# A change to a kernel

A Trainium2 kernel in raw Bass. Each change is traced through the code before it is run; then its result is given, and at the end why.

## The inputs

From the reference program:

~~~python
kernel_name = 'mk_gps_d1_gnn_r8_794c06'
~~~

The reference program's inputs, by name, type and shape:

~~~text
x: float32 [6250, 256]
src: int32 [100000]
dst: int32 [100000]
edge_attr_16: float32 [100000, 16]
edge_attr_4: float32 [100000, 4]
L0_gnn_W_n: float32 [256, 256]
L0_gnn_attn_l: float32 [8, 32, 4]
L0_gnn_attn_r: float32 [8, 32, 4]
L0_gnn_attn_m: float32 [8, 16, 4]
L0_mix_w_qkv: float32 [1536, 256]
L0_mix_w_out: float32 [256, 512]
L0_mix_b_out: float32 [256]
L0_ffn_router_w: float32 [8, 256]
L0_ffn_w1: float32 [8, 682, 256]
L0_ffn_w2: float32 [8, 256, 682]
L0_ffn_w3: float32 [8, 682, 256]
~~~

## The kernel

This version passes the check below. Parts that the changes do not touch are left out, as marked.

~~~python
from contextlib import ExitStack
import numpy as np
import concourse.bass as bass
from concourse import mybir
P = 128
F32 = mybir.dt.float32
I32 = mybir.dt.int32
ALU = mybir.AluOpType
ACT = mybir.ActivationFunctionType
AX = mybir.AxisListType
ds = bass.ds
NODES, DIM = 6250, 256
EDGES, EPRO, TYPES = 100000, 16, 4
GHEADS, GDIM = 8, 32
MHEADS, MDIM = 8, 64
INNER = MHEADS * MDIM
EXPERTS, HID = 8, 682
# ... lines 18 to 20 left out
NT = 2 * -(-NODES // (2 * P))
NP = NT * P
KC = DIM // P
ET = 7
GROUP = ET * P
NG = 4 * -(-EDGES // (4 * GROUP))
# ... lines 27 to 30 left out
HT = GHEADS * TYPES
ROW = DIM + HT
AGG = DIM + GHEADS
HC = 6
HW = -(-HID // HC)
HP = HC * HW
SENT = DIM + 2
BLK = 2 * P
CAP = NP + BLK
NBLK = 2 * -(-((2 * NODES + EXPERTS * (BLK - 1)) // BLK) // 2)
TRASH = float(1 << 20)
def build(nc, x, src, dst, dst_first, dst_last, dst_head, dst_tail, dst_before, dst_after, dst_cols, mask, epro,
# ... lines 43 to 48 left out
    with ExitStack() as ctx:
        ident = ctx.enter_context(nc.sbuf_tensor("ident", [P, P], F32))
        iota_row = ctx.enter_context(nc.sbuf_tensor("iota_row", [P, P], F32))
        iota_col = ctx.enter_context(nc.sbuf_tensor("iota_col", [P, 1], F32))
        zeros = ctx.enter_context(nc.sbuf_tensor("zeros", [P, 512], F32))
# ... lines 54 to 60 left out
def turns(eng, count, last=False):
    def run(body):
        body(0)
        with eng.Fori(1, count - last) as i:
            body(i)
        if last:
            body(count - 1)
    return run
def is_first(i):
    return isinstance(i, int) and i == 0
def tools(nc, ctx, tag):
    def sb(name, shape, dt=F32):
        return ctx.enter_context(nc.sbuf_tensor(f"{tag}_{name}", shape, dt))
    def ps(name):
        return ctx.enter_context(nc.psum_tensor(f"{tag}_{name}", [P, 512], F32))
    taken = []
    ctx.callback(lambda: (nc.clear_and_free_semaphores(taken), nc.all_engine_barrier()))
    def sem(name):
        taken.append(nc.alloc_semaphore(f"{tag}_{name}"))
        return taken[-1]
    passed = sem("passed")
    def hold(eng):
        eng.sem_inc(passed, 1)
    def sems(name, n=2):
        return [sem(f"{name}{j}") for j in range(n)]
    return sb, ps, sem, sems, hold
def constants(nc, ident, iota_row, iota_col, zeros, eps_col):
    with ExitStack() as ctx:
        sb, ps, sem, sems, hold = tools(nc, ctx, "const")
# ... lines 90 to 107 left out
def project_and_mix(nc, x, w_n, w_nT, attn_lr, w_kvT, w_q, w_oT, ident, eps_col, zeros, xnT_d, table, er_table, agg_d, mix):
    WID = DIM + 2 * HT
# ... lines 110 to 112 left out
    TURNS = NT // 2
    with ExitStack() as ctx:
        sb, ps, sem, sems, hold = tools(nc, ctx, "proj")
# ... lines 116 to 122 left out
        xT, proj = sb("xT", [P, 2, KC, P]), sb("proj", [P, 2, WID])
# ... lines 124 to 127 left out
        pT, pP, pdots = ps("T"), [ps("P0"), ps("P1")], ps("dots")
# ... lines 129 to 131 left out
        x_in, stats_ok, mv_ok, sd_ok, rs_ok, xn_ok, turned, xT_ok, projected, proj_ok, stored = (
            sems(n) for n in ("x_in", "stats", "mv", "sd", "rs", "xn", "turned", "xT", "projected", "proj_ok", "stored"))
# ... lines 134 to 139 left out
        def exists(i, b, d):
            return not isinstance(i, int) or 0 <= 2 * i + b + d < NT
# ... lines 142 to 177 left out
        def _(dve):
# ... lines 179 to 219 left out
            w3 = wkv[:, :, :].rearrange("p k (g d) -> p (k g) d", d=MDIM)
# ... lines 221 to 295 left out
        def _(pe):
            def turn_nodes(i, b):
                pe.wait_ge(xn_ok[b], i + 1)
                pe.wait_ge(xT_ok[1 - b], i + b)
                for k in range(KC):
                    last = pe.transpose(pT[:, (b * KC + k) * P:(b * KC + k + 1) * P], xn[:, b, k * P:(k + 1) * P], ident[:, :])
                last.then_inc(turned[b], 1)
            def project(i, b):
                pe.wait_ge(xT_ok[b], i + 1)
                pe.wait_ge(proj_ok[b], i)
                for k in range(KC):
                    last = pe.matmul(pP[b][:, 0:WID], xT[:, b, k, :], wcat[:, k, :], start=(k == 0), stop=(k == KC - 1))
                last.then_inc(projected[b], 1)
            def keys_and_values(i, b):
                pe.wait_ge(kn_ok[b], i)
                pe.wait_ge(vc_ok[b], i)
                for h in range(2):
                    for k in range(KC):
                        last = pe.matmul(pkv[b][h][:, :], xT[:, b, k, :], wkv[:, k, h * INNER:(h + 1) * INNER],
                                         start=(k == 0), stop=(k == KC - 1))
                last.then_inc(kv_ok[b], 1)
            def dots(i, b):
                pe.wait_ge(kn_ok[b], i + 1)
                pe.wait_ge(vc_ok[b], i + 1)
                for q in range(PAIRS):
                    last = pe.matmul(pdots[:, q * P:(q + 1) * P], vc[:, b, q * P:(q + 1) * P],
# ... lines 322 to 324 left out
            for m in range(KC):
                for k in range(KC):
                    last = pe.matmul(pP[0][:, m * 2 * HT:(m + 1) * 2 * HT], wn_T[:, k, m * P:(m + 1) * P],
# ... lines 328 to 353 left out
            for c in range(KC):
                for q in range(PAIRS):
                    last = pe.matmul(pP[c][:, 0:DIM], wq[:, q, c * P:(c + 1) * P], t1[:, q, :],
                                     start=(q == 0), stop=(q == PAIRS - 1))
                last.then_inc(m_done, 1)
def edges(nc, src, dst, dst_first, dst_last, dst_head, dst_tail, dst_before, dst_after, dst_cols, mask, epro, attn_m,
# ... lines 360 to 362 left out
    with ExitStack() as ctx:
        sb, ps, sem, sems, hold = tools(nc, ctx, "edge")
# ... lines 365 to 396 left out
        penx_ok, osum_ok, stored, carry_up = (sems(n) for n in ("penx", "osum", "stored", "carry_up"))
# ... lines 398 to 402 left out
        def after(i, b):
# ... lines 404 to 409 left out
        def _(sp):
# ... lines 411 to 436 left out
            def store(g, c, u):
# ... lines 438 to 440 left out
                sp.wait_ge(stored[1 - c], 16 * (u + c))
                hold(sp)
                sp.dma_start(agg_d[ds(w, P), :], osum[:, c, :]).then_inc(stored[c], 16)
# ... lines 444 to 454 left out
            for c in range(2):
                sp.wait_ge(stored[c], 16 * (NG // 2))
# ... lines 457 to 474 left out
        def _(dve):
# ... lines 476 to 516 left out
            def step(i, b, front, back):
# ... lines 518 to 533 left out
                if front:
                    mk = mask_all[:, ds(g, 1), :, :].rearrange("p o t (h y) -> p (o t) h y", h=1).to_broadcast([P, ET, H, TT])
                    dve.wait_ge(z_ok[c], u + 1)
                    dve.tensor_tensor(z4, z4, mk, ALU.mult).then_inc(zm_ok[c], 1)
# ... lines 538 to 548 left out
                if front:
                    dve.wait_ge(s_ok[c], u + 1)
                    dve.scalar_tensor_tensor(e[:, c, :], e[:, c, :], SLOPE, e[:, c, :], ALU.mult, ALU.max).then_inc(e_ok[c], 1)
                if back:
                    dve.wait_ge(m3_ok[cp], up + 1)
                    dve.tensor_tensor(q[:, cp, :], e[:, cp, :], m3[:, cp, :], ALU.subtract).then_inc(q_ok[cp], 1)
                    dve.tensor_tensor(fd[:, cp, :], pB[0:1, cp * 2 * H:cp * 2 * H + H], m_ht[4][0:1, :, 0], ALU.subtract).then_inc(fd_ok[cp], 1)
# ... lines 556 to 562 left out
                if back:
                    g4 = G[:, bp, :, 0:DIM].rearrange("p t (h d) -> p t h d", h=H)
                    dve.wait_ge(p_ok[bp], ip + 1)
                    dve.tensor_tensor(g4, g4, G[:, bp, :, DIM:AGG].rearrange("p t (h o) -> p t h o", o=1)
                                      .to_broadcast([P, ET, H, GDIM]), ALU.mult).then_inc(msg_ok[bp], 1)
# ... lines 568 to 589 left out
                if back:
# ... lines 591 to 594 left out
                    dve.tensor_tensor(cs[:, cp, 0:DIM].rearrange("p (h d) -> p h d", h=H), pC[0:1, 0:DIM].rearrange("p (h d) -> p h d", h=H),
                                      fac[:, cp, :].rearrange("p (h o) -> p h o", o=1).to_broadcast([1, H, GDIM]), ALU.mult).then_inc(cs_ok[cp], 1)
                    dve.tensor_tensor(cs[:, cp, DIM:AGG], pC[0:1, DIM:AGG], fac[:, cp, :], ALU.mult).then_inc(cs_ok[cp], 1)
# ... lines 598 to 603 left out
        def _(act):
# ... lines 605 to 612 left out
            def spread_penalties(i, b):
                g, c, u = place(i, b)
                act.wait_ge(b_ok[c], u)
                for k, a in enumerate((pen_prev, pen_next)):
                    act.activation(penx[:, c, k, :].rearrange("p (h t) -> p h t", h=H), a[:, ds(g, 1), :].to_broadcast([P, H, ET]),
                                   ACT.Copy).then_inc(penx_ok[c], 1)
            def keep_sums(i, b):
# ... lines 620 to 624 left out
                if not (is_first(i) and b < 2):
                    act.wait_ge(stored[c], 16 * u)
                act.activation(osum[:, c, :], pO[c][:, 0:AGG], ACT.Copy).then_inc(osum_ok[c], 1)
# ... lines 628 to 652 left out
        def _(pe):
            pe.wait_ge(ready, 1)
            pe.wait_ge(small_in, 48)
            def scores(i, b):
# ... lines 657 to 660 left out
                for t in range(ET):
                    last = pe.matmul(pR[c][:, t * HT:(t + 1) * HT], oht[:, c, t * P:(t + 1) * P], erw[:, c, :], start=True, stop=True)
                last.then_inc(r_done[c], 1)
# ... lines 664 to 719 left out
def edges_of_wide_groups(nc, widest, src_all, dst_i, dst_first, rel, span, mask_all, edge_pens, e0, features, erw, pens,
# ... lines 721 to 723 left out
    with ExitStack() as ctx:
        sb, ps, sem, sems, hold = tools(nc, ctx, "wide")
# ... lines 726 to 733 left out
        cleared, loaded, gathered, indexed, edge_scores, spread = (
            sem(n) for n in ("cleared", "loaded", "gathered", "indexed", "edge_scores", "spread"))
        scored, scanned, tails_up, chain_scanned, turned, turned_back, shifted, scaled, weighted, fac_ok, fd_ok = (
            sem(n) for n in ("scored", "scanned", "tails_up", "chain_scanned", "turned", "turned_back", "shifted", "scaled",
                             "weighted", "fac", "fd"))
        messages, carried_ok, oh_ok, moved, summed, kept_ok, last_up, stored, osum_ok = (
            sem(n) for n in ("messages", "carried", "oh", "moved", "summed", "kept", "last_up", "stored", "osum"))
# ... lines 741 to 746 left out
        def _(sp):
            def group(g):
# ... lines 749 to 755 left out
                def window(v, j):
                    sp.wait_ge(osum_ok, v + 1)
                    hold(sp)
                    sp.dma_start(agg_d[ds(w + j * P, P), :], osum[:, 0, :]).then_inc(stored, 16)
                    sp.wait_ge(stored, v * 16 + 16)
# ... lines 761 to 782 left out
        def _(dve):
            def group(g):
# ... lines 785 to 794 left out
                dve.tensor_tensor(z4, z4, mk, ALU.mult).then_inc(scored, 1)
# ... lines 796 to 798 left out
                dve.scalar_tensor_tensor(e[:, :], e[:, :], SLOPE, e[:, :], ALU.mult, ALU.max).then_inc(scored, 1)
# ... lines 800 to 815 left out
                dve.tensor_tensor(turn[:, 0, :], rb[:, 0, 0:P], pens[:, 0, 0, :], ALU.add).then_inc(turned, 1)
                dve.tensor_tensor(turn[:, 1, :], lb[:, 0, 1:P + 1], pens[:, 0, 1, :], ALU.add).then_inc(turned, 1)
# ... lines 818 to 828 left out
                dve.tensor_tensor(e[:, :], e[:, :], m[:, :], ALU.subtract).then_inc(shifted, 1)
                dve.tensor_tensor(fd[:, :], pB[0:1, 0:H], m[0:1, :].rearrange("p (h t) -> p h t", h=H)[:, :, 0],
                                  ALU.subtract).then_inc(fd_ok, 1)
                g4 = G[:, 0, :, 0:DIM].rearrange("p t (h d) -> p t h d", h=H)
                dve.wait_ge(weighted, g + 1)
                dve.tensor_tensor(g4, g4, G[:, 0, :, DIM:AGG].rearrange("p t (h o) -> p t h o", o=1)
                                  .to_broadcast([P, ET, H, GDIM]), ALU.mult).then_inc(messages, 1)
                dve.wait_ge(fac_ok, g + 1)
                dve.wait_ge(kept_ok, g * NWIN)
                dve.tensor_tensor(carried[:, 0:DIM].rearrange("p (h d) -> p h d", h=H), kept[:, 0:DIM].rearrange("p (h d) -> p h d", h=H),
                                  fac[:, :].rearrange("p (h o) -> p h o", o=1).to_broadcast([1, H, GDIM]), ALU.mult).then_inc(carried_ok, 1)
                dve.tensor_tensor(carried[:, DIM:AGG], kept[:, DIM:AGG], fac[:, :], ALU.mult).then_inc(carried_ok, 1)
                dve.wait_ge(carried_ok, 2 * g + 2)
                def window(v, j):
                    dve.wait_ge(oh_ok, 2 * v)
                    if isinstance(j, int):
                        dve.tensor_copy(distance[:, :], rel[:, ds(g, 1), :].rearrange("p o t -> p (o t)")).then_inc(moved, 1)
                        dve.tensor_tensor(to_last[:, :], span[:, ds(g, 1)], iota_col[:, :], ALU.subtract).then_inc(moved, 1)
# ... lines 847 to 872 left out
        def _(act):
            def group(g):
                for k, a in enumerate((pen_prev, pen_next)):
                    act.wait_ge(kept_ok, g * NWIN)
                    act.activation(penx[:, k, :].rearrange("p (h t) -> p h t", h=H), a[:, ds(g, 1), :].to_broadcast([P, H, ET]),
                                   ACT.Copy).then_inc(spread, 1)
# ... lines 879 to 883 left out
                def window(v, j):
                    act.wait_ge(summed, v + 1)
                    act.wait_ge(stored, v * 16)
                    act.activation(osum[:, 0, :], pO[:, 0:AGG], ACT.Copy).then_inc(osum_ok, 1)
# ... lines 888 to 892 left out
        def _(pe):
            def group(g):
# ... lines 895 to 902 left out
                pe.wait_ge(turned, 2 * g + 2)
# ... lines 904 to 924 left out
def feed_forward(nc, x, xnT_d, agg_d, mix, b_out, router, w1T, w3T, w2T, ident, eps_col, zeros, out):
    E = EXPERTS
    sent_d = nc.dram_tensor("rows_by_expert", [E * CAP + BLK, SENT], F32).ap()
    y_d = nc.dram_tensor("expert_outputs", [2 * NP, DIM], F32).ap()
    with ExitStack() as outer:
        counts = outer.enter_context(nc.sbuf_tensor("counts", [P, E], F32))
        x2 = outer.enter_context(nc.sbuf_tensor("x_after_mixing", [P, NT, DIM], F32))
        with ExitStack() as inner:
            xn = inner.enter_context(nc.sbuf_tensor("x_normalised", [P, NT, DIM], F32))
# ... lines 934 to 938 left out
def combine(nc, x, xnT_d, agg_d, mix, b_out, router, ident, eps_col, x2, xn_kept, logits):
    E, TURNS = EXPERTS, NT // 2
    with ExitStack() as ctx:
        sb, ps, sem, sems, hold = tools(nc, ctx, "comb")
        xt, ag, xT = sb("x", [P, 2, DIM]), sb("agg", [P, 2, AGG]), sb("xT", [P, 2, KC * P])
# ... lines 944 to 947 left out
        pm, pT, pl = [ps("m0"), ps("m1")], [ps("T0"), ps("T1")], [ps("l0"), ps("l1")]
        const_in, ones_ok = sem("const_in"), sem("ones")
        tile_in, mixed, turned, xT2_ok, routed, lg_ok, kept = (
            sems(n) for n in ("tile_in", "mixed", "turned", "xT2", "routed", "lg", "kept"))
        den_ok, rden_ok, gr_ok, xa_ok, x2_ok, stats_ok, mv_ok, sd_ok, rs_ok, xn_ok = (
            sems(n) for n in ("den", "rden", "gr", "xa", "x2", "stats", "mv", "sd", "rs", "xn"))
        def other(i, b, d):
            return i + (b + d) // 2, (b + d) % 2
        def exists(i, b, d):
            return not isinstance(i, int) or 0 <= 2 * i + b + d < NT
        block = ctx.enter_context(nc.Block())
        @block.sync
        def _(sp):
            def load(i, b):
# ... lines 962 to 967 left out
                sp.dma_start(xT[:, b, :], xnT_d[ds(t, 1), :, :].rearrange("o p n -> (o p) n")).then_inc(tile_in[b], 16)
# ... lines 969 to 976 left out
        def _(dve):
# ... lines 978 to 983 left out
            def graph_part(i, b):
                dve.wait_ge(rden_ok[b], i + 1)
                dve.tensor_tensor(gr[:, b, :].rearrange("p (h d) -> p h d", h=GHEADS), ag[:, b, 0:DIM].rearrange("p (h d) -> p h d", h=GHEADS),
                                  rden[:, b, :].rearrange("p (h o) -> p h o", o=1).to_broadcast([P, GHEADS, GDIM]), ALU.mult).then_inc(gr_ok[b], 1)
# ... lines 988 to 996 left out
            def _(i):
                for b in range(2):
                    following, more = other(i, b, 1), exists(i, b, 1)
# ... lines 1000 to 1013 left out
                    if more:
                        graph_part(*following)
                    dve.wait_ge(sd_ok[b], i + 1)
                    dve.reciprocal(rs[:, b:b + 1], sd[:, b:b + 1]).then_inc(rs_ok[b], 1)
                    if more:
                        add_graph_part(*following)
                    dve.wait_ge(rs_ok[b], i + 1)
                    dve.wait_ge(turned[b], i)
                    dve.wait_ge(kept[b], i)
                    dve.tensor_scalar(xn[:, b, :], x2_t, mv[:, b, 0:1], rs[:, b:b + 1], ALU.subtract, ALU.mult).then_inc(xn_ok[b], 1)
        @block.scalar
        def _(act):
            def keep_logits(i, b):
                act.wait_ge(routed[b], i + 1)
                act.activation(logits[:, ds(2 * i + b, 1), :].rearrange("p o e -> p (o e)"), pl[b][:, 0:E], ACT.Copy).then_inc(lg_ok[b], 1)
            @turns(act, TURNS)
            def _(i):
                for b in range(2):
                    act.wait_ge(mv_ok[b], i + 1)
                    act.activation(sd[:, b:b + 1], mv[:, b, 1:2], ACT.Sqrt, bias=eps_col[:, 0:1]).then_inc(sd_ok[b], 1)
                    if not (is_first(i) and b == 0):
                        keep_logits(*other(i, b, -1))
                    act.wait_ge(turned[b], i + 1)
                    act.wait_ge(routed[b], i)
                    act.activation(xT2[:, b, :], pT[b][:, 0:KC * P], ACT.Copy).then_inc(xT2_ok[b], 1)
                    act.activation(xn_kept[:, ds(2 * i + b, 1), :].rearrange("p o n -> p (o n)"), xn[:, b, :], ACT.Copy).then_inc(kept[b], 1)
            keep_logits(TURNS - 1, 1)
        @block.tensor
        def _(pe):
            def attention_part(i, b):
                pe.wait_ge(tile_in[b], 48 * i + 48)
                pe.wait_ge(x2_ok[b], i)
                for k in range(KC):
                    pe.matmul(pm[b][:, 0:DIM], xT[:, b, k * P:(k + 1) * P], mix[:, k, :], start=(k == 0), stop=False)
                pe.matmul(pm[b][:, 0:DIM], one_row[:, :], bias[:, :], start=False, stop=True).then_inc(mixed[b], 1)
            def turn_nodes(i, b):
                pe.wait_ge(xn_ok[b], i + 1)
                pe.wait_ge(xT2_ok[b], i)
                for k in range(KC):
                    last = pe.transpose(pT[b][:, k * P:(k + 1) * P], xn[:, b, k * P:(k + 1) * P], ident[:, :])
                last.then_inc(turned[b], 1)
            def expert_logits(i, b):
                pe.wait_ge(xT2_ok[b], i + 1)
                pe.wait_ge(lg_ok[b], i)
                for k in range(KC):
                    last = pe.matmul(pl[b][:, 0:E], xT2[:, b, k * P:(k + 1) * P], rw[:, k, :], start=(k == 0), stop=(k == KC - 1))
                last.then_inc(routed[b], 1)
# ... lines 1061 to 1063 left out
            @turns(pe, TURNS, last=True)
            def _(i):
                for b in range(2):
                    if exists(i, b, 1):
                        attention_part(*other(i, b, 1))
                    if exists(i, b, -1):
                        expert_logits(*other(i, b, -1))
                    turn_nodes(i, b)
            expert_logits(TURNS - 1, 1)
def route(nc, xn, logits, sent_d, counts):
    E, RB = EXPERTS, 5
    with ExitStack() as ctx:
        sb, ps, sem, sems, hold = tools(nc, ctx, "route")
        iota_i, node_i, code = sb("iota_i", [P, E], I32), sb("node_i", [P, NT], I32), sb("code", [P, NT, 2], I32)
# ... lines 1078 to 1084 left out
        top, gates, slot, slot_i = sb("top", [P, 2, NT]), sb("gates", [P, NT, 2]), sb("slot", [P, NT, 2]), sb("slot_i", [P, NT, 2], I32)
        before = [sb("before0", wide), sb("before1", wide)]
        rows, slot_now = sb("rows", [P, RB, 2, SENT]), sb("slot_now", [P, RB, 2], I32)
        p_rank, p_total = ps("rank"), ps("total")
        counted, tri, own, exponents_in, exponents, chosen_ok, ranked, slots_ok, counts_ok = (
            sem(n) for n in ("counted", "tri", "own", "exponents_in", "exponents", "chosen", "ranked", "slots_ok", "counts_ok"))
        rows_ok, sent = sems("rows", RB), sems("sent", RB)
# ... lines 1092 to 1097 left out
        def _(pool):
# ... lines 1099 to 1106 left out
            @turns(pool, NT // RB)
            def _(i):
                for b in range(RB):
                    pool.wait_ge(rows_ok[b], 4 * i + 4)
                    hold(pool)
                    for k in range(2):
                        pool.indirect_dma_start(sent_d, bass.IndirectOffsetOnAxis(slot_now[:, b, k:k + 1], 0), rows[:, b, k, :], None,
                                                bounds_check=E * CAP - 1, oob_is_err=False).then_inc(sent[b], 16)
# ... lines 1115 to 1117 left out
        def _(dve):
# ... lines 1119 to 1125 left out
            dve.tensor_tensor(work[:, :, :], logits[:, :, :], over_experts(tile_max[:, :]), ALU.subtract).then_inc(exponents_in, 1)
# ... lines 1127 to 1129 left out
            then(dve.tensor_scalar(region[:, :], iota_e[:, :], float(CAP), None, ALU.mult))
            then(dve.tensor_scalar(valid[:, :], node_f[:, :], float(NODES), None, ALU.is_lt))
            then(dve.tensor_scalar(past_all[:, :], valid[:, :], -TRASH, TRASH, ALU.mult, ALU.add))
# ... lines 1133 to 1135 left out
            then(dve.tensor_tensor(prob[:, :, :], equal[:, :, :], over_experts(first[:, :]), ALU.mult))
            for k in range(2):
                left = (prob, work)[k]
                then(dve.tensor_reduce(top[:, k, :], left[:, :, :], AX.X, ALU.max))
                then(dve.tensor_tensor(equal[:, :, :], left[:, :, :], over_experts(top[:, k, :]), ALU.is_equal))
                then(dve.scalar_tensor_tensor(index[:, :, :], equal[:, :, :], -float(E), over_nodes(iota_e[:, :]), ALU.mult, ALU.add))
                then(dve.tensor_reduce(first[:, :], index[:, :, :], AX.X, ALU.min))
                then(dve.tensor_tensor(chosen[:, k, :, :], index[:, :, :], over_experts(first[:, :]), ALU.is_equal))
                if k == 0:
                    then(dve.scalar_tensor_tensor(work[:, :, :], chosen[:, 0, :, :], -2.0, prob[:, :, :], ALU.mult, ALU.add))
            then(dve.tensor_tensor(equal[:, :, :], chosen[:, 0, :, :], chosen[:, 1, :, :], ALU.add))
            dve.tensor_tensor(chosen_of[:, :, :], equal[:, :, :], over_experts(valid[:, :]), ALU.mult).then_inc(chosen_ok, 1)
# ... lines 1148 to 1150 left out
            for k in range(2):
                then(dve.tensor_tensor(gates[:, :, k], top[:, k, :], first[:, :], ALU.mult))
# ... lines 1153 to 1162 left out
            for k in range(2):
                then(dve.tensor_tensor(equal[:, :, :], chosen[:, k, :, :], index[:, :, :], ALU.mult))
# ... lines 1165 to 1167 left out
            @turns(dve, NT // RB)
            def _(i):
                for b in range(RB):
                    t = ds(RB * i + b, 1)
                    dve.wait_ge(sent[b], 32 * i)
                    dve.tensor_copy(rows[:, b, :, DIM:DIM + 1].bitcast(I32), code[:, t, :].rearrange("p o (k n) -> p (o k) n", n=1)).then_inc(rows_ok[b], 1)
                    dve.tensor_copy(rows[:, b, :, DIM + 1:SENT], gates[:, t, :].rearrange("p o (k n) -> p (o k) n", n=1)).then_inc(rows_ok[b], 1)
                    dve.tensor_copy(slot_now[:, b, :], slot_i[:, t, :].rearrange("p o k -> p (o k)")).then_inc(rows_ok[b], 1)
        @block.scalar
        def _(act):
            act.wait_ge(exponents_in, 1)
            act.activation(equal[:, :, :], work[:, :, :], ACT.Exp).then_inc(exponents, 1)
            @turns(act, NT // RB)
            def _(i):
                for b in range(RB):
                    act.wait_ge(sent[b], 32 * i)
                    act.activation(rows[:, b, :, 0:DIM], xn[:, ds(RB * i + b, 1), :].to_broadcast([P, 2, DIM]), ACT.Copy).then_inc(rows_ok[b], 1)
        @block.tensor
        def _(pe):
            pe.wait_ge(counted, 5)
            pe.wait_ge(chosen_ok, 1)
            every = chosen_of[:, :, :].rearrange("p t e -> p (t e)")
            pe.matmul(p_total[:, 0:NT * E], ones[:, :], every, start=True, stop=True)
            pe.matmul(p_rank[:, 0:NT * E], upper[:, :], every, start=True, stop=True).then_inc(ranked, 1)
def experts(nc, sent_d, counts, w1T, w3T, w2T, ident, zeros, y_d):
# ... lines 1193 to 1201 stand in the diff
        more, nblk, ends = sb("more", [1, E, J]), sb("nblk", [1, E]), sb("ends", [1, E])
        blk_i, blk_f = sb("blk_i", [1, NBLK], I32), sb("blk_f", [1, NBLK])
        past, which, took, start = sb("past", [1, NBLK, E]), sb("which", [1, NBLK]), sb("took", [1, NBLK, E]), sb("start", [1, NBLK])
        row_f, row0, ex_f = sb("row_f", [1, NBLK]), sb("row0", [1, NBLK]), sb("ex_f", [1, NBLK])
# ... lines 1206 to 1215 stand in the diff
            pool.iota(cap_i[:, :], [[CAP, E]], base=0, channel_multiplier=0).then_inc(counted, 1)
            pool.iota(step_i[:, :], [[BLK, J]], base=0, channel_multiplier=0).then_inc(counted, 1)
            pool.iota(blk_i[:, :], [[1, NBLK]], base=0, channel_multiplier=0).then_inc(counted, 1)
            pool.iota(filler[:, :, DIM:DIM + 1].bitcast(I32), [[0, TB], [0, 1]], base=2 * NP, channel_multiplier=0).then_inc(counted, 1)
            @turns(pool, NBLK // 2)
            def _(i):
                for b in range(2):
# ... lines 1223 to 1229 stand in the diff
        @block.vector
        def _(dve):
            n = 0
            def then(ins, sem=own):
                nonlocal n
                n += 1
                ins.then_inc(own, 1)
                dve.wait_ge(own, n)
            dve.wait_ge(counted, 4)
            then(dve.memset(filler[:, :, 0:DIM], 0.0))
            then(dve.memset(filler[:, :, DIM + 1:SENT], 0.0))
            then(dve.tensor_copy(cap_f[:, :], cap_i[:, :]))
            then(dve.tensor_copy(step_f[:, :], step_i[:, :]))
            then(dve.tensor_copy(blk_f[:, :], blk_i[:, :]))
            then(dve.tensor_copy(fill_i[:, :], counts[0:1, :]))
            then(dve.tensor_tensor(cnt[:, :], counts[0:1, :], cap_f[:, :], ALU.subtract))
            then(dve.tensor_tensor(more[:, :, :], cnt[:, :].rearrange("p (e o) -> p e o", o=1).to_broadcast([1, E, J]),
                                   step_f[:, :].rearrange("p (o j) -> p o j", o=1).to_broadcast([1, E, J]), ALU.is_gt))
            then(dve.tensor_reduce(nblk[:, :], more[:, :, :], AX.X, ALU.add))
            then(dve.tensor_copy(ends[:, :], nblk[:, :]))
            for e in range(1, E):
                then(dve.tensor_tensor(ends[:, e:e + 1], ends[:, e:e + 1], ends[:, e - 1:e], ALU.add))
            then(dve.tensor_tensor(past[:, :, :], blk_f[:, :].rearrange("p (s o) -> p s o", o=1).to_broadcast([1, NBLK, E]),
                                   ends[:, :].rearrange("p (o e) -> p o e", o=1).to_broadcast([1, NBLK, E]), ALU.is_ge))
            then(dve.tensor_reduce(which[:, :], past[:, :, :], AX.X, ALU.add))
            then(dve.tensor_tensor(took[:, :, :], past[:, :, :], nblk[:, :].rearrange("p (o e) -> p o e", o=1).to_broadcast([1, NBLK, E]), ALU.mult))
            then(dve.tensor_reduce(start[:, :], took[:, :, :], AX.X, ALU.add))
            then(dve.tensor_tensor(row0[:, :], blk_f[:, :], start[:, :], ALU.subtract))
            then(dve.tensor_scalar(row0[:, :], row0[:, :], float(BLK), None, ALU.mult))
            then(dve.scalar_tensor_tensor(row_f[:, :], which[:, :], float(CAP), row0[:, :], ALU.mult, ALU.add))
# ... lines 1260 to 1280 stand in the diff
            for e in range(E):
                r0 = sp.value_load(fill_i[0:1, e:e + 1], min_val=0, max_val=E * CAP - BLK)
# ... lines 1283 to 1364 stand in the diff
    steps = [(W * j, W, P) for j in range(whole)]
    steps += [(r // P, 1, min(P, NODES - r)) for r in range(whole * W * P, NODES, P)]
    with ExitStack() as ctx:
        sb, ps, sem, sems, hold = tools(nc, ctx, "fin")
        B = 3
        yt, ys = sb("y", [P, B, W, 2, DIM]), sb("ys", [P, B, W, DIM])
        y_in, sum_ok, done, stored = (sems(n, B) for n in ("y_in", "sum", "done", "stored"))
        block = ctx.enter_context(nc.Block())
        @block.sync
        def _(sp):
            for j, (t, w, n) in enumerate(steps):
                b, u = j % B, j // B
                sp.wait_ge(sum_ok[b], u)
                sp.dma_start(yt[0:n, b, 0:w, :, :], y_d[2 * t * P:2 * (t * P + (w - 1) * P + n), :]
                             .rearrange("(w p k) d -> p w k d", w=w, k=2)).then_inc(y_in[b], 16)
        @block.vector
        def _(dve):
            for j, (t, w, n) in enumerate(steps):
                b, u = j % B, j // B
                dve.wait_ge(y_in[b], 16 * u + 16)
                dve.wait_ge(stored[b], 16 * u)
# ... lines 1386 to 1389 left out
        def _(act):
            for j, (t, w, n) in enumerate(steps):
                b, u = j % B, j // B
                act.wait_ge(done[b], u + 1)
                act.dma_start(out[t * P:t * P + (w - 1) * P + n, :].rearrange("(w p) d -> p w d", w=w), ys[0:n, b, 0:w, :]).then_inc(stored[b], 16)
            for b in range(B):
                act.wait_ge(stored[b], 16 * ((len(steps) + B - 1 - b) // B))
def kernel(**inputs):
# ... lines 1398 to 1406 left out
    before = np.concatenate([np.full(1, -1, dst.dtype), tail[:-1]])
    after = np.concatenate([head[1:], np.full(1, -1, dst.dtype)])
    chain = [rows(v.reshape(NG, P), NG + 2) for v in (head, tail, before, after)]
    first, last = rows(grouped[:, 0, 0], NG + 2)[None], rows(grouped[:, -1, -1], NG + 2)[None]
# ... lines 1411 to 1420 left out
    def hidden_columns(w):
        out = np.zeros((EXPERTS, DIM, HP), w.dtype)
        out[:, :, :HID] = w.transpose(0, 2, 1)
        return out
    w2T = np.zeros((EXPERTS, HP, DIM), np.float32)
    w2T[:, :HID] = a["L0_ffn_w2"].transpose(0, 2, 1)
    arrays = dict(
        x=rows(a["x"], NP), src=src.reshape(NG, P, ET).transpose(1, 0, 2), dst=grouped.transpose(1, 0, 2),
        dst_first=first, dst_last=last, dst_head=chain[0], dst_tail=chain[1], dst_before=chain[2], dst_after=chain[3],
# ... lines 1430 to 1432 left out
        w1T=hidden_columns(a["L0_ffn_w1"]), w3T=hidden_columns(a["L0_ffn_w3"]), w2T=w2T)
# ... lines 1434 to 1440 left out
~~~

## The check

Each version is built for the chip and then run in the instruction-level simulator with its race detector on. The run must end, and the outputs must be finite and agree with the reference within bounds. A version can fail by a data race, a semaphore race, a deadlock, NaN or inf, wrong values, a read of memory that it has not written, or a refusal by the build. The simulator fills memory that was never written with NaN and refuses most reads of bytes that still belong to an earlier tile.

## Change 1, to the kernel above

~~~diff
--- before.py
+++ after.py
@@ -1193,9 +1193,15 @@
     E, TB = EXPERTS, BLK // P
     with ExitStack() as ctx:
         sb, ps, sem, sems, hold = tools(nc, ctx, "ffn")
-        w1, w3, w2 = sb("w1", [P, 2, KC, HP]), sb("w3", [P, 2, KC, HP]), sb("w2", [HW, 2, HC, DIM])
-        xr, xT, y = sb("xr", [P, 2, TB, SENT]), sb("xT", [P, 2, KC, BLK]), sb("y", [P, 2, TB, DIM])
-        s1, h = sb("s1", [HW, 2, 2, BLK]), sb("h", [HW, 3, 2, BLK])
+        F32R = mybir.dt.float32r
+        shapes = ([P, KC, HP], [P, KC, HP], [HW, HC, DIM])
+        w_whole = [sb(f"w_whole{j}", [p, n, m]) for j, (p, n, m) in enumerate(shapes)]
+        w_high = [sb(f"w_high{j}", [p, 2, n, m], F32R) for j, (p, n, m) in enumerate(shapes)]
+        w_low = [sb(f"w_low{j}", [p, 2, n, m], F32R) for j, (p, n, m) in enumerate(shapes)]
+        xr, tags, y = sb("xr", [P, 2, TB, SENT]), sb("tags", [P, 2, TB, 2]), sb("y", [P, 2, TB, DIM])
+        x_high, x_low = sb("x_high", [P, 2, KC, BLK], F32R), sb("x_low", [P, 2, KC, BLK], F32R)
+        s1, h = sb("s1", [HW, 2, 2, BLK]), sb("h", [HW, 2, BLK])
+        h_high, h_low = sb("h_high", [HW, 3, 2, BLK], F32R), sb("h_low", [HW, 3, 2, BLK], F32R)
         J = NP // BLK
         filler = sb("filler", [P, TB, SENT])
         cap_i, cap_f, cnt, step_i, step_f = sb("cap_i", [1, E], I32), sb("cap_f", [1, E]), sb("cnt", [1, E]), sb("step_i", [1, J], I32), sb("step_f", [1, J])
@@ -1206,10 +1212,17 @@
         tab, fill_i, fill_f = sb("tab", [1, 2, NBLK], I32), sb("fill_i", [1, E], I32), sb("fill_f", [1, E])
         ph1, ph3, py, pT = [ps("h1a"), ps("h1b")], [ps("h3a"), ps("h3b")], [ps("ya"), ps("yb")], [ps("Ta"), ps("Tb")]
         counted, own, table_ok, filled = sem("counted"), sem("own"), sem("table_ok"), sem("filled")
-        w_in, x_in, turned, xT_ok, y_up, y_ok, stored = (sems(n) for n in ("w_in", "x_in", "turned", "xT", "y_up", "y", "stored"))
+        x_in, turned, x_high_ok, x_low_ok, tags_ok, y_up, y_ok, stored = (
+            sems(n) for n in ("x_in", "turned", "x_high", "x_low", "tags", "y_up", "y", "stored"))
         h_up, s_ok = sems("h_up"), sems("s")
-        h_ok = sems("h", 3)
-        y_used = sem("y_used")
+        w_in, w_high_ok, w_low_ok, h_ok, h_high_ok, h_low_ok = (sems(n, 3) for n in ("w_in", "w_high", "w_low", "h", "h_high", "h_low"))
+        TURNS = NBLK // 2
+        def banks_of(i, b, g):
+            return (3 * b + g) % 2, 3 * i + (3 * b + g) // 2
+        def following(i, b):
+            return (i, 1) if b == 0 else (i + 1, 0)
+        def exists(i, b):
+            return not isinstance(i, int) or i < TURNS
         block = ctx.enter_context(nc.Block())
         @block.gpsimd
         def _(pool):
@@ -1223,7 +1236,7 @@
                     pool.wait_ge(y_ok[b], TB * i + TB)
                     hold(pool)
                     for tt in range(TB):
-                        pool.indirect_dma_start(y_d, bass.IndirectOffsetOnAxis(xr[:, b, tt, DIM:DIM + 1].bitcast(I32), 0),
+                        pool.indirect_dma_start(y_d, bass.IndirectOffsetOnAxis(tags[:, b, tt, 0:1].bitcast(I32), 0),
                                                 y[:, b, tt, :], None, bounds_check=2 * NODES - 1, oob_is_err=False).then_inc(stored[b], 16)
             for b in range(2):
                 pool.wait_ge(stored[b], 16 * TB * (NBLK // 2))
@@ -1260,21 +1273,45 @@
             then(dve.tensor_scalar(tab[:, 0, :], row_f[:, :], float(E * CAP), None, ALU.min))
             then(dve.tensor_scalar(tab[:, 1, :], which[:, :], float(E - 1), None, ALU.min))
             dve.sem_inc(table_ok, 1)
-            @turns(dve, NBLK // 2)
+            def low_weights(i, b, j):
+                dve.wait_ge(w_high_ok[j], 2 * i + b + 1)
+                dve.tensor_tensor(w_low[j][:, b, :, :], w_whole[j][:, :, :], w_high[j][:, b, :, :].bitcast(F32),
+                                  ALU.subtract).then_inc(w_low_ok[j], 1)
+            def low_rows(i, b):
+                dve.wait_ge(x_high_ok[b], i + 1)
+                dve.tensor_tensor(x_low[:, b, :, :].rearrange("p k n -> p (k n)"), pT[b][:, :],
+                                  x_high[:, b, :, :].rearrange("p k n -> p (k n)").bitcast(F32), ALU.subtract).then_inc(x_low_ok[b], 1)
+            def keep_tags(i, b):
+                dve.wait_ge(x_in[b], 16 * i + 16)
+                dve.wait_ge(stored[b], 16 * TB * i)
+                dve.tensor_copy(tags[:, b, :, :].bitcast(I32), xr[:, b, :, DIM:SENT].bitcast(I32)).then_inc(tags_ok[b], 1)
+            low_rows(0, 0)
+            keep_tags(0, 0)
+            for j in range(3):
+                low_weights(0, 0, j)
+            @turns(dve, TURNS, last=True)
             def _(i):
                 for b in range(2):
-                    s = 2 * i + b
+                    s, after = 2 * i + b, following(i, b)
                     for g in range(3):
-                        q = (3 * b + g) % 2
-                        nq = 3 * i + (3 * b + g) // 2
+                        q, nq = banks_of(i, b, g)
                         dve.wait_ge(s_ok[q], nq + 1)
-                        dve.wait_ge(y_up[1 - b], TB * i + TB * b)
-                        dve.tensor_tensor(h[:, g, :, :].rearrange("p c n -> p (c n)"), s1[:, q, :, :].rearrange("p c n -> p (c n)"),
+                        dve.wait_ge(h_low_ok[(g - 1) % 3], s + (g > 0))
+                        dve.tensor_tensor(h[:, :, :].rearrange("p c n -> p (c n)"), s1[:, q, :, :].rearrange("p c n -> p (c n)"),
                                           ph3[q][0:HW, :], ALU.mult).then_inc(h_ok[g], 1)
+                        dve.wait_ge(h_high_ok[g], s + 1)
+                        dve.tensor_tensor(h_low[:, g, :, :], h[:, :, :], h_high[:, g, :, :].bitcast(F32), ALU.subtract).then_inc(h_low_ok[g], 1)
+                        if exists(*after):
+                            if g == 1:
+                                low_rows(*after)
+                            if g == 2:
+                                keep_tags(*after)
+                            low_weights(*after, g)
                     dve.wait_ge(stored[b], 16 * TB * i)
                     dve.wait_ge(y_up[b], TB * i + TB)
+                    dve.wait_ge(tags_ok[b], i + 1)
                     for tt in range(TB):
-                        dve.tensor_scalar(y[:, b, tt, :], py[tt][:, 0:DIM], xr[:, b, tt, DIM + 1:SENT], None, ALU.mult).then_inc(y_ok[b], 1)
+                        dve.tensor_scalar(y[:, b, tt, :], py[tt][:, 0:DIM], tags[:, b, tt, 1:2], None, ALU.mult).then_inc(y_ok[b], 1)
         @block.sync
         def _(sp):
             sp.wait_ge(table_ok, 1)
@@ -1283,82 +1320,108 @@
                 sp.dma_start(sent_d[ds(r0, BLK), :].rearrange("(t p) n -> p t n", p=P), filler[:, :, :]).then_inc(filled, 16)
             sp.dma_start(sent_d[E * CAP:E * CAP + BLK, :].rearrange("(t p) n -> p t n", p=P), filler[:, :, :]).then_inc(filled, 16)
             sp.wait_ge(filled, 16 * (E + 1))
-            @turns(sp, NBLK // 2)
+            @turns(sp, TURNS)
             def _(i):
                 for b in range(2):
                     s = 2 * i + b
                     r0 = sp.value_load(tab[0:1, 0, ds(s, 1)], min_val=0, max_val=E * CAP)
                     ex = sp.value_load(tab[0:1, 1, ds(s, 1)], min_val=0, max_val=E - 1)
-                    sp.wait_ge(stored[b], 16 * TB * i)
+                    sp.wait_ge(turned[b], i)
+                    sp.wait_ge(tags_ok[b], i)
                     hold(sp)
                     sp.dma_start(xr[:, b, :, :], sent_d[ds(r0, BLK), :].rearrange("(t p) n -> p t n", p=P)).then_inc(x_in[b], 16)
-                    sp.wait_ge(y_up[b], TB * i)
-                    hold(sp)
-                    for w, wT in ((w1, w1T), (w3, w3T)):
-                        sp.dma_start(w[:, b, :, :], wT[ds(ex, 1), :, :].rearrange("o (k p) n -> p (o k) n", p=P)).then_inc(w_in[b], 16)
-                    sp.dma_start(w2[:, b, :, :], w2T[ds(ex, 1), :, :].rearrange("o (k p) n -> p (o k) n", p=HW)).then_inc(w_in[b], 16)
-            sp.wait_ge(stored[0], 16 * TB * (NBLK // 2))
-            sp.dma_start(xr[:, 0, :, :], sent_d[E * CAP:E * CAP + BLK, :].rearrange("(t p) n -> p t n", p=P)).then_inc(x_in[0], 16)
+                    for j, wT in enumerate((w1T, w3T, w2T)):
+                        sp.wait_ge(w_low_ok[j], s)
+                        hold(sp)
+                        sp.dma_start(w_whole[j][:, :, :], wT[ds(ex, 1), :, :].rearrange("o (k p) n -> p (o k) n", p=(P, P, HW)[j])
+                                     ).then_inc(w_in[j], 16)
         @block.scalar
         def _(act):
-            def transposed(i, b):
+            def high_weights(i, b, j):
+                act.wait_ge(w_in[j], 16 * (2 * i + b) + 16)
+                if not is_first(i):
+                    if j < 2:
+                        q, nq = banks_of(i, b, 2)
+                        act.wait_ge(h_up[q], nq - 2)
+                    else:
+                        act.wait_ge(y_up[b], TB * i)
+                act.activation(w_high[j][:, b, :, :], w_whole[j][:, :, :], ACT.Copy).then_inc(w_high_ok[j], 1)
+            def high_rows(i, b):
                 act.wait_ge(turned[b], i + 1)
-                act.activation(xT[:, b, :, :].rearrange("p k n -> p (k n)"), pT[b][:, :], ACT.Copy).then_inc(xT_ok[b], 1)
-            @turns(act, NBLK // 2)
+                if not is_first(i):
+                    q, nq = banks_of(i, b, 2)
+                    act.wait_ge(h_up[q], nq - 2)
+                act.activation(x_high[:, b, :, :].rearrange("p k n -> p (k n)"), pT[b][:, :], ACT.Copy).then_inc(x_high_ok[b], 1)
+            high_rows(0, 0)
+            for j in range(3):
+                high_weights(0, 0, j)
+            @turns(act, TURNS, last=True)
             def _(i):
                 for b in range(2):
-                    transposed(i, b)
+                    s, after = 2 * i + b, following(i, b)
                     for g in range(3):
-                        q = (3 * b + g) % 2
-                        nq = 3 * i + (3 * b + g) // 2
+                        q, nq = banks_of(i, b, g)
                         act.wait_ge(h_up[q], nq + 1)
                         act.activation(s1[:, q, :, :].rearrange("p c n -> p (c n)"), ph1[q][0:HW, :], ACT.Silu).then_inc(s_ok[q], 1)
+                        act.wait_ge(h_ok[g], s + 1)
+                        act.wait_ge(y_up[1 - b], TB * (i + b))
+                        act.activation(h_high[:, g, :, :], h[:, :, :], ACT.Copy).then_inc(h_high_ok[g], 1)
+                        if exists(*after):
+                            if g == 1:
+                                high_rows(*after)
+                            high_weights(*after, g)
         @block.tensor
         def _(pe):
             def transposes(i, b):
                 pe.wait_ge(x_in[b], 16 * i + 16)
-                pe.wait_ge(xT_ok[b], i)
+                pe.wait_ge(x_low_ok[b], i)
                 for k in range(KC):
                     for tt in range(TB):
                         last = pe.transpose(pT[b][:, k * BLK + tt * P:k * BLK + (tt + 1) * P], xr[:, b, tt, k * P:(k + 1) * P], ident[:, :])
                 last.then_inc(turned[b], 1)
+            def product(out, left, right, start, stop):
+                pe.matmul(out, left[0], right[0], start=start, stop=False)
+                pe.matmul(out, left[0], right[1], start=False, stop=False)
+                return pe.matmul(out, left[1], right[0], start=False, stop=stop)
             def hidden(i, b, g):
-                q = (3 * b + g) % 2
-                for w, p in ((w1, ph1), (w3, ph3)):
+                q, nq = banks_of(i, b, g)
+                for j, p in ((0, ph1), (1, ph3)):
+                    if g == 0:
+                        pe.wait_ge(w_low_ok[j], 2 * i + b + 1)
                     for m in range(2):
                         for k in range(KC):
                             c0 = (2 * g + m) * HW
-                            last = pe.matmul(p[q][0:HW, m * BLK:(m + 1) * BLK], w[:, b, k, c0:c0 + HW], xT[:, b, k, :],
-                                             start=(k == 0), stop=(k == KC - 1))
+                            last = product(p[q][0:HW, m * BLK:(m + 1) * BLK], [w[j][:, b, k, c0:c0 + HW] for w in (w_high, w_low)],
+                                           [a[:, b, k, :] for a in (x_high, x_low)], k == 0, k == KC - 1)
                 last.then_inc(h_up[q], 1)
-            def outputs(s, b, g):
-                pe.wait_ge(h_ok[g], s + 1)
+            def outputs(i, b, g):
+                pe.wait_ge(h_low_ok[g], 2 * i + b + 1)
+                if g == 0:
+                    pe.wait_ge(w_low_ok[2], 2 * i + b + 1)
                 for tt in range(TB):
                     for m in range(2):
-                        last = pe.matmul(py[tt][:, 0:DIM], h[:, g, m, tt * P:(tt + 1) * P], w2[:, b, 2 * g + m, :],
-                                         start=(g == 0 and m == 0), stop=(g == 2 and m == 1))
+                        last = product(py[tt][:, 0:DIM], [a[:, g, m, tt * P:(tt + 1) * P] for a in (h_high, h_low)],
+                                       [w[2][:, b, 2 * g + m, :] for w in (w_high, w_low)], g == 0 and m == 0, g == 2 and m == 1)
                     if g == 2:
                         last.then_inc(y_up[b], 1)
             transposes(0, 0)
-            @turns(pe, NBLK // 2)
+            @turns(pe, TURNS, last=True)
             def _(i):
                 for b in range(2):
                     s = 2 * i + b
-                    pe.wait_ge(w_in[b], 48 * i + 48)
-                    pe.wait_ge(xT_ok[b], i + 1)
+                    pe.wait_ge(x_low_ok[b], i + 1)
                     pe.wait_ge(h_ok[1], s)
                     hidden(i, b, 0)
                     pe.wait_ge(h_ok[2], s)
                     hidden(i, b, 1)
                     pe.wait_ge(y_ok[1 - b], TB * (i + b))
-                    outputs(s, b, 0)
+                    outputs(i, b, 0)
+                    if exists(*following(i, b)):
+                        transposes(*following(i, b))
+                    pe.wait_ge(h_ok[0], s + 1)
                     hidden(i, b, 2)
-                    outputs(s, b, 1)
-                    if b == 0:
-                        transposes(i, 1)
-                    else:
-                        transposes(i + 1, 0)
-                    outputs(s, b, 2)
+                    outputs(i, b, 1)
+                    outputs(i, b, 2)
 def finish(nc, x2, y_d, out):
     W = 4
     whole = NODES // (W * P)
~~~

### Trace

1. The hunks, in order.
- Hunk 1: `w1, w3, w2` become `w_whole` (single, F32), `w_high` and `w_low` (two slots, F32R). `xT` becomes `x_high`/`x_low`, `tags` is added, `h` becomes single, and `h_high`/`h_low` have three slots.
- Hunk 2: new semaphores for each part, three each for the weights and `h`. Adds `banks_of`, `following`, `exists`, `TURNS`; `xT_ok` and `y_used` go.
- Hunk 3: the scatter reads its index from `tags` instead of `xr`.
- Hunk 4: DVE gets `low_weights`, `low_rows`, `keep_tags`, a prologue and a peeled last turn.
- Hunk 5: SP loads under new waits and the dummy final `xr` load goes. ACT makes the high parts. PE issues three matmuls per product in a new order, with a guarded transpose.

2. Constants. NT = 50, NP = 6400, HW = 114, HP = 684, KC = 2, TB = 2. NBLK: 14540 // 256 = 56, which is even, so NBLK = 56 and TURNS = 28.

3. Does it fit? `w_whole` is 5472+5472+6144 = 17088 bytes per partition; `w_high` and `w_low` are 34176 each, giving 85440. `xr` 4128, `tags` 32, `y` 4096, `x_high`+`x_low` 8192, `s1` 4096, `h` 2048, `h_high`+`h_low` 12288. The sum is 120320. `filler` is 2064 and the table buffers are near 7 KB. `x2` is 50*256*4 = 51200 and the constants are near 3 KB. About 183 KB against about 208 KiB leaves more than 5 KiB. `xn` (another 51200) sits in the `inner` stack; the call site is left out, but `experts` takes neither `xn` nor `x2`, and a separate `inner` scope exists to free `xn`. PSUM stays at eight banks. The semaphores number 16+4+18+4+1 = 43.

4. Legal operands? Both sides of each `product` are F32R, written as F32R by ACT Copy or DVE subtract. Column widths 114, 128 and 256 are even, and the output stays in one bank. DVE operations take one PSUM input at most: `pT[b]` with `x_high`, `ph3[q]` with `s1`. All operands start at partition 0, so no quadrant hazard arises. Shapes match: `[P, KC, HP]`, `[HW, HC, DIM]`, and 512 columns for the rows.

5. Weights: `w_whole[j]` is overwritten after `sp.wait_ge(w_low_ok[j], s)`. For s = 1 this needs one low part, made in the DVE prologue. `low_weights` waits `w_high_ok[j]`, so ACT's read has also finished. One DMA is in flight per `w_in[j]`; ACT waits 16*s+16, which is complete landing.

6. Could `w_high[j][:, b]` be overwritten while PE reads it? Hidden call number G = 3s+g uses bank G % 2 and count G // 2, exactly `banks_of`. For (1,0), g=2 gives q=0, nq=4, and the wait is `h_up[0] >= 2`. Block 0's hidden 2 is G=2 on bank 0, its second increment. For (1,1): G=11, q=1, nq=5, wait 3; block 1's hidden 2 is G=5, the third on bank 1. At (14,0) the same offset of six calls holds. For w2, `y_up[b] >= TB*i` means the previous block in that slot ended. The low parts inherit this through `w_high_ok`. `is_first` skips only i = 0, where both slots are fresh.

7. Rows: PE rewrites `pT[b]` after `x_low_ok[b] >= i`; DVE's read follows ACT's by `x_high_ok`, so three engines take the bank in turn. `x_high` has the same h_up wait as step 6, and `x_low` follows it. `xr` has two readers, PE and `keep_tags`; SP waits `turned[b]` and `tags_ok[b]`, both >= i. The removed `stored` wait is no longer needed, since the scatter reads `tags`.

8. `tags`: `keep_tags(i, b)` waits `stored[b] >= 32*i`, both scatters of the previous use. The first scatter of (0,0) waits `y_ok[0] >= 2`, after DVE waited `tags_ok[0] >= 1`, so the tags are written. Is the int32 copy exact? The Trainium skill's VectorE page says integers pass through fp32, exact only below 2^24. The row code is under that. The gate's bits, near 2^30, could lose at most a half step of 2^6, about 2^-17 relative if the copy converts. That is a small error, not a wrong index.

9. Single `h`: DVE waits `h_low_ok[(g - 1) % 3] >= s + (g > 0)`. At s=0, g=0 it needs 0; at g=1, 1; at s=1, g=0 `h_low_ok[2] >= 1`. That low part waited for `h_high_ok`, so ACT had finished reading `h`. DVE's own read-after-write of `h` passes through the ACT round trip, a real semaphore wait. `h_high[g]` waits `y_up[1-b] >= TB*(i+b)`: (0,1) needs 2 on `y_up[0]`, block 0's two increments; (1,0) needs 2 on `y_up[1]`, block 1's.

10. Banks `ph1`/`ph3` and `s1`: call G must follow DVE's product G-2. PE waits `h_ok[1] >= s`, `h_ok[2] >= s`, then `h_ok[0] >= s+1` before hidden 2. These are G-2 in each case. ACT's Silu into `s1[q]` follows `h_up`, hence the same waits.

11. Accumulation: `product` passes `start` only to its first matmul and `stop` only to its third. The two `m` groups in one bank are sequential, so the second clear does not touch an open sum. `py[tt]` starts at g=0, m=0 and no other group opens there; the waits on `y_ok[1-b]` give 2 for (0,1) and 2 for (1,0), the evacuation of the preceding block. Hidden calls between outputs use other banks. The terms high*high, high*low and low*high omit only low*low.

12. Can it lock? Prologue: SP loads xr and weights of block 0, PE transposes, ACT high rows, DVE low rows, then weights in the same j order on ACT and DVE. In block s, ACT at g=1 waits `turned` for s+1. PE transposes after `outputs(…, 0)`, which needs `h_low_ok[0]`, `w_low_ok[2]` and `y_ok` of s-1, all earlier on DVE. ACT has issued `h_high[1]` before this wait, so DVE reaches `low_rows`. Hidden 2 needs only `h_ok[0]`. SP's load of s+1 weights needs the low parts of s, already made, and its `xr` load needs tags and turns of s-1. `keep_tags(s+1)` waits the scatter of s-1, whose `y_ok` came at the end of s-1. No cycle closes.

13. Last turn: for (27,1), `following` gives (28,0), and `exists` is false on PE, ACT and DVE because the turn is peeled with an integer. SP runs 28 turns, 56 loads, all consumed. The removed dummy load matched the removed extra transpose. Inside the Fori, i is 1..26, so i+1 <= 27.

14. Is a semaphore wait open to stray increments? Each new semaphore has a single producer, and `x_in[b]` is refilled only after both waiters passed, by `turned` and `tags_ok`. `w_in[j]` likewise through `w_low_ok`.

15. Names: `sems("w_high", 3)` and the buffer `w_high0` share the string `ffn_w_high0`, but one is a semaphore and the other a tensor; whether the builder shares a namespace is not shown. The remaining risks are that name clash and the rounding of F32R. The riskiest new access is ACT rewriting `w_high[j][:, b]`, closed by `act.wait_ge(h_up[q], nq - 2)` for w1 and w3 and by `act.wait_ge(y_up[b], TB * i)` for w2. No fault was found, so a pass is forecast.

Verdict before the run: it passes the check (chance of passing: 83 in 100).

### Result

The version passed the check.

## Why change 1 passed

A near version failed with a data race:

~~~text
RaceCondition: Single-core race (core 0)
WRITE(ffn_h) without proper synchronization with prior op READ(ffn_h) which is DVE instruction #3647, but this WRITE is only synchronized with DVE instructions through #3646.
Prior Instruction I-4528 : DVE TensorTensor wait:S[ffn_h_high0]>=1 out=[dt.float32r@ffn_h_low_set:[[1536, 114], [1, 512]]] in=[dt.float32@ffn_h_set:[[512, 114], [1, 512]], dt.float32@ffn_h_high_set:[[1536, 114], [1, 512]]] op=AluOpType.subtract  update:S[ffn_h_low0]++1
[cut]
~~~

From that version to this one:

~~~diff
--- before.py
+++ after.py
@@ -1297,4 +1297,5 @@
                         q, nq = banks_of(i, b, g)
                         dve.wait_ge(s_ok[q], nq + 1)
+                        dve.wait_ge(h_low_ok[(g - 1) % 3], s + (g > 0))
                         dve.tensor_tensor(h[:, :, :].rearrange("p c n -> p (c n)"), s1[:, q, :, :].rearrange("p c n -> p (c n)"),
                                           ph3[q][0:HW, :], ALU.mult).then_inc(h_ok[g], 1)
~~~

The easiest place to break is the single buffer `h`. DVE's product rewrites all of it for each `g`, while both ACT's `h_high` copy and DVE's own `h_low` subtract read it. Program order on DVE is not enough for the race detector.

The near version's message names the earlier read: the subtract into `ffn_h_low` that waits `S[ffn_h_high0]>=1` and increments `ffn_h_low0`, DVE #3647. The write of `ffn_h` was synchronized with DVE only through #3646. The message does not print the writer; it is likely the next product, `g = 1` of block 0. In the printed code the waits between the two, `w_high_ok[0]` and `s_ok[q]`, say nothing about that subtract.

The one differing line, `dve.wait_ge(h_low_ok[(g - 1) % 3], s + (g > 0))`, asks for exactly it: `h_low_ok[0] >= 1` at `s = 0, g = 1`, and `h_low_ok[2] >= 1` at `s = 1, g = 0`. It covers ACT too, because the subtract waited for `h_high_ok`.

The deciding rule comes from the message: on DVE an overwrite must be ordered after the engine's own earlier read, by a wait or an explicit drain. The Trainium skill's VectorE page shows same-engine read-after-write as unsafe; it does not measure this write-after-read, so harm on a chip is not shown.

The trace in hindsight. The forecast was right, and step 9 decided it, quoting the line the near version lacks and evaluating it at three trips. Step 8 is false in one number: "about 2^-17 relative". Bits in [2^29, 2^30) have a conversion spacing of 2^6, so rounding loses at most 2^5 of 2^23, which is 2^-18.

Step 15's doubt about a tensor and a semaphore both named `ffn_w_high0` is settled for this build by the pass. F32R rounding stayed within the check's bounds. Step 3 leaned on left-out lines for the release of `xn`; the build found space.

To carry over. When a multi-slot buffer is cut to a single one, list every reader, the writer's own engine included, and find for each a completion wait before the next write. A later semaphore wait for another operand orders the read only if its chain of waits passes through that read's completion.
